# A change to a kernel

A Trainium2 kernel in raw Bass. Each change is traced through the code before it is run; then its result is given, and at the end why.

## The inputs

The reference program's inputs, by name, type and shape:

~~~text
x: float32 [2, 2048, 512]
ctx_1024: float32 [2, 128, 512]
mask_BxS2_ik0: int32 [2, 128]
g_xattn: float32 [1]
g_ffn: float32 [1]
L0_xattn_w_q: float32 [512, 512]
L0_xattn_w_kv: float32 [512, 1024]
L0_xattn_w_proj: float32 [512, 512]
L0_xattn_b_proj: float32 [512]
L0_xattn_g_x: float32 [512]
L0_xattn_b_x: float32 [512]
L0_xattn_g_kv: float32 [512]
L0_xattn_b_kv: float32 [512]
L0_ffn_ln_gamma: float32 [512]
L0_ffn_ln_beta: float32 [512]
L0_ffn_fc1_q: int32 [512, 2048]
L0_ffn_fc1_scales: float32 [4, 2048]
L0_ffn_fc1_bias: float32 [2048]
L0_ffn_fc2_q: int32 [2048, 512]
L0_ffn_fc2_scales: float32 [16, 512]
L0_ffn_fc2_bias: float32 [512]
~~~

## The kernel

This version passes the check below. Parts that the changes do not touch are left out, as marked.

~~~python
from contextlib import ExitStack
import numpy as np
import concourse.bass as bass
from concourse import mybir
F32 = mybir.dt.float32
F32R = mybir.dt.float32r
F16 = mybir.dt.float16
BF16 = mybir.dt.bfloat16
I32 = mybir.dt.int32
ALU = mybir.AluOpType
ACT = mybir.ActivationFunctionType
AX = mybir.AxisListType
P = 128
HEAD = 32
HG = P // HEAD
CHUNK = 512
EPS = 1e-5
FILL = -1e9
def after(eng, semaphore, count):
    if not isinstance(count, int) or count > 0:
        eng.wait_ge(semaphore, count)
def build(nc, x, ctx, mask, g_xattn, g_ffn, w_q, w_kv, w_proj, b_proj, g_x, b_x, g_kv, b_kv,
          ln_gamma, ln_beta, fc1_q, fc1_scales, fc1_bias, fc2_q, fc2_scales, fc2_bias, out):
    B, S, D = x.shape
    KEYS = ctx.shape[1]
    F = fc1_q.shape[1]
    KB = D // P
    FB = F // P
    TT = CHUNK // P
    NCHUNK = B * S // CHUNK
    SCALE = HEAD ** -0.5
    assert B == 2 and KEYS == P and KB == HG and FB % 4 == 0 and NCHUNK % 2 == 0
# ... lines 33 to 42 left out
    with ExitStack() as whole:
        def sb(name, shape, dt, scope=whole):
            return scope.enter_context(nc.sbuf_tensor(name, shape, dt))
# ... lines 46 to 55 left out
        with ExitStack() as attn:
# ... lines 57 to 60 left out
            k_hi, k_lo = (ab(n, [P, B, KB, HG, KEYS], F32R) for n in ("k_hi", "k_lo"))
            v_parts = [ab(f"v{n}", [P, B, D], BF16) for n in range(3)]
            fill_col = ab("fill_col", [P, B], F32)
            minus_row = ab("minus_row", [P, HG, KEYS], F32R)
            ones16 = ab("ones16", [P, HEAD], BF16)
            bp_rows = ab("bp_rows", [P, D], F32)
            max_row = [ab(f"max_row{n}", [P, CHUNK], F32R) for n in range(2)]
# ... lines 68 to 70 left out
def setup(nc, env):
    g = env.get
    (ctx, mask, w_q, w_kv, w_proj, b_proj, ident, cols, gates, half_gate, expo, b2_rows, k_hi, k_lo, v_parts,
     fill_col, minus_row, ones16, bp_rows, max_row) = (g(n) for n in (
         "ctx", "mask", "w_q", "w_kv", "w_proj", "b_proj", "ident", "cols", "gates", "half_gate", "expo",
         "b2_rows", "k_hi", "k_lo", "v_parts", "fill_col", "minus_row", "ones16", "bp_rows", "max_row"))
    B, D, KB, FB, KEYS, TT = (g(n) for n in ("B", "D", "KB", "FB", "KEYS", "TT"))
# ... lines 78 to 80 left out
    with ExitStack() as scope:
        def sb(name, shape, dt):
            return scope.enter_context(nc.sbuf_tensor(name, shape, dt))
# ... lines 84 to 105 left out
        minus_f = sb("minus_f", [P, HG, KEYS], F32)
# ... lines 107 to 133 left out
        def _(act):
# ... lines 135 to 147 left out
            for k in range(KB):
                act.wait_ge(ctx_turned, k + 1)
                nc.scalar.activation(ctx_t[:, k, :], ps[k % 2][:, 0:B * KEYS], ACT.Identity,
                                     bias=bkv_c[:, k:k + 1], scale=gkv_c[:, k:k + 1]).then_inc(ctx_t_ready, 1)
# ... lines 152 to 154 left out
        def _(pool):
# ... lines 156 to 173 left out
            link(nc.gpsimd.affine_select(out=minus_f[:, :, :], in_=minus_f[:, :, :], compare_op=ALU.not_equal,
                                         fill=-1.0, base=0, pattern=[[-1, HG], [0, KEYS]], channel_multiplier=1))
            nc.gpsimd.tensor_copy(minus_row[:, :, :], minus_f[:, :, :])
            pool.wait_ge(act_step, 1)
            for k in range(KB):
                nc.gpsimd.tensor_tensor(g("wq_lo")[:, k, :], wq_raw[:, k, :], g("wq_hi")[:, k, :].bitcast(F32), ALU.subtract)
# ... lines 180 to 205 left out
        def _(dve):
# ... lines 207 to 210 left out
                dve.wait_ge(dve_step, done[0])
            nc.vector.memset(k_hi[:, :, :, :, :].bitcast(F32), 0.0)
            link(nc.vector.memset(k_lo[:, :, :, :, :].bitcast(F32), 0.0))
            dve.wait_ge(ctx_loaded, 16)
            for b in range(B):
                last = nc.vector.bn_stats(stats[:, b, :], ctx_sb[:, b, :])
            link(last)
            for b in range(B):
                last = nc.vector.bn_aggr(mean_var[:, b, :], stats[:, b, :])
            last.then_inc(ctx_stats, 1)
            dve.wait_ge(ctx_rstd, 1)
            for b in range(B):
                last = nc.vector.tensor_scalar(ctx_n[:, b, :], ctx_sb[:, b, :], mean_var[:, b, 0:1], rstd[:, b:b + 1],
                                               ALU.subtract, ALU.mult)
            last.then_inc(ctx_normed, 1)
            dve.wait_ge(vec_t, 1)
            nc.vector.tensor_copy(cols[:, :], ps_cols[:, 0:NV]).then_inc(cols_ready, 1)
            dve.wait_ge(mask_loaded, 16 * (1 + B))
            nc.vector.tensor_scalar(masked[:, :], mask_rows[:, :], 0.0, None, ALU.is_equal)
            link(nc.vector.tensor_scalar(valid[:, :], mask_rows[:, :], 0.0, None, ALU.not_equal))
            link(nc.vector.reduce_sum(n_valid[:, :], valid[:, :].rearrange("p (b k) -> p b k", b=B), AX.X))
            nc.vector.tensor_scalar(some_valid[:, :], n_valid[:, :], 1.0, None, ALU.min)
            link(nc.vector.tensor_scalar(divisor[:, :], n_valid[:, :], 1.0, None, ALU.max))
            link(nc.vector.reciprocal(inv_divisor[:, :], divisor[:, :]))
            link(nc.vector.tensor_scalar(fill_a[:, :], mask_col[:, :], 0.0, FILL, ALU.is_equal, ALU.mult))
            nc.vector.tensor_tensor(fill_col[:, :], fill_a[:, :], some_valid[:, :], ALU.mult)
            dve.wait_ge(tanh_ready, 2)
            dve.wait_ge(wp_loaded, 16)
            link(nc.vector.tensor_scalar(wp_raw[:, :, :], wp_raw[:, :, :], gates[:, 0:1], None, ALU.mult))
            link(nc.vector.tensor_copy(g("wp_hi")[:, :, :], wp_raw[:, :, :]))
            nc.vector.tensor_tensor(g("wp_lo")[:, :, :], wp_raw[:, :, :], g("wp_hi")[:, :, :].bitcast(F32), ALU.subtract)
            dve.wait_ge(bias_loaded, 32)
            nc.vector.tensor_scalar(bp_rows[:, :], bp_rows[:, :], gates[:, 0:1], None, ALU.mult)
            nc.vector.tensor_scalar(b2_rows[:, :], b2_rows[:, :], half_gate[:, :], None, ALU.mult)
            for m in range(KB):
                dve.wait_ge(k_done, m + 1)
                last = nc.vector.tensor_tensor(k_masked[:, m, :], ps_k[m][:, 0:B * KEYS], valid[:, :], ALU.mult)
            link(last)
            link(nc.vector.reduce_sum(k_sum[:, :, :], k_masked[:, :, :].rearrange("p m (b k) -> p m b k", b=B), AX.X))
            for b in range(B):
                last = nc.vector.tensor_scalar(k_mean[:, :, b], k_sum[:, :, b], inv_divisor[:, b:b + 1], None, ALU.mult)
            link(last)
            for m in range(KB):
                for b in range(B):
                    keys = slice(b * KEYS, (b + 1) * KEYS)
                    last = nc.vector.scalar_tensor_tensor(
                        out=k_full[:, m, b, :], in0=masked[:, keys], scalar=k_mean[:, m, b:b + 1],
                        in1=k_masked[:, m, keys], op0=ALU.mult, op1=ALU.add)
            link(last)
            for b in range(B):
                for j in range(HG):
                    at = slice(HEAD * j, HEAD * (j + 1))
                    last = nc.vector.tensor_copy(k_hi[at, b, :, j, :], k_full[at, :, b, :])
            link(last)
            for b in range(B):
                for j in range(HG):
                    at = slice(HEAD * j, HEAD * (j + 1))
                    nc.vector.tensor_tensor(k_lo[at, b, :, j, :], k_full[at, :, b, :], k_hi[at, b, :, j, :].bitcast(F32),
                                            ALU.subtract)
            for b in range(B):
                dve.wait_ge(v_done, b + 1)
                link(nc.vector.tensor_copy(v_parts[0][:, b, :], ps_v[b][:, :]))
                link(nc.vector.tensor_tensor(v_rest[:, b, :], ps_v[b][:, :], v_parts[0][:, b, :], ALU.subtract))
                link(nc.vector.tensor_copy(v_parts[1][:, b, :], v_rest[:, b, :]))
                nc.vector.tensor_tensor(v_parts[2][:, b, :], v_rest[:, b, :], v_parts[1][:, b, :], ALU.subtract)
def split_product(nc, out, stationary, moving):
    n = len(stationary)
    for k, ((s_hi, s_lo), (m_hi, m_lo)) in enumerate(zip(stationary, moving)):
        nc.tensor.matmul(out, s_hi, m_hi, start=(k == 0), stop=False)
        nc.tensor.matmul(out, s_hi, m_lo, start=False, stop=False)
        last = nc.tensor.matmul(out, s_lo, m_hi, start=False, stop=(k == n - 1))
    return last
def attention(nc, env):
    g = env.get
    eps, pause = g("eps"), g("pause")
    (wq_hi, wq_lo, wp_hi, wp_lo, k_hi, k_lo, v_parts, fill_col, minus_row, ones16, bp_rows, max_row, ident, expo,
     gx_c, bx_c, x_chunks, x_tiles, x1_tiles) = (g(n) for n in (
         "wq_hi", "wq_lo", "wp_hi", "wp_lo", "k_hi", "k_lo", "v_parts", "fill_col", "minus_row", "ones16", "bp_rows",
         "max_row", "ident", "expo", "gx_c", "bx_c", "x_chunks", "x_tiles", "x1_tiles"))
    B, D, KB, TT, KEYS, NCHUNK, SCALE = (g(n) for n in ("B", "D", "KB", "TT", "KEYS", "NCHUNK", "SCALE"))
# ... lines 291 to 297 stand in the diff
        def sem(name):
            return scope.enter_context(nc.semaphore(name))
        x_in = sb("x_in", [P, TT, D], F32)
        x_norm = sb("x_norm", [P, TT, D], F32)
        xt_f = [sb(f"xt_f{n}", [P, CHUNK], F32) for n in range(2)]
        xt_hi = [sb(f"xt_hi{n}", [P, KB, CHUNK], F32R) for n in range(2)]
        xt_lo = [sb(f"xt_lo{n}", [P, KB, CHUNK], F32R) for n in range(2)]
        q_f = [sb(f"q_f{n}", [P, CHUNK], F32) for n in range(2)]
# ... lines 306 to 312 stand in the diff
        o_f = [sb(f"o_f{n}", [P, CHUNK], F32) for n in range(2)]
        o_hi = [sb(f"o_hi{n}", [P, KB, CHUNK], F32R) for n in range(2)]
        o_lo = [sb(f"o_lo{n}", [P, KB, CHUNK], F32R) for n in range(2)]
        x_res = [sb(f"x_res{n}", [P, D], F32) for n in range(2)]
        x1_out = [sb(f"x1_out{n}", [P, D], F32) for n in range(2)]
        stats = sb("x_stats", [P, TT, 6], F32)
        mean_var = sb("x_mean_var", [P, TT, 2], F32)
        ln_a, ln_r1, ln_b, ln_c, ln_r2, ln_r = (sb(n, [P, TT], F32) for n in
                                                ("ln_a", "ln_r1", "ln_b", "ln_c", "ln_r2", "ln_r"))
        def psum(name):
            return scope.enter_context(nc.psum_tensor(name, [P, 512], F32))
        ps_max = [psum("ps_max0"), psum("ps_max1")]
        ps_s = [psum("ps_s0"), psum("ps_s1")]
        ps_o, ps_den = psum("ps_o"), psum("ps_den")
        ps_qm = psum("ps_qm")
        ps_xp = psum("ps_xp")
        x_loaded = sem("x_loaded")
        res_loaded = [sem("res_loaded0"), sem("res_loaded1")]
        x1_stored = [sem("x1_stored0"), sem("x1_stored1")]
        (stats_some, stats_ready, ln_step, rstd_ready, norm_ready, xt_turned, xt_f_ready, xt_hi_ready, xt_lo_ready,
         q_done, q_f_ready, q_hi_ready, q_lo_ready, max_done, max_taken, max_turned, max_row_ready, s_done,
         p_f_ready, p_hi_ready, p_lo_dve, p_lo_pool, pv_done, den_inv, o_f_ready, o_hi_ready, o_lo_ready,
         proj_done, x1_ready, res_biased) = (sem(n) for n in (
             "stats_some", "stats_ready", "ln_step", "rstd_ready", "norm_ready", "xt_turned", "xt_f_ready",
             "xt_hi_ready", "xt_lo_ready", "q_done", "q_f_ready", "q_hi_ready", "q_lo_ready", "max_done",
             "max_taken", "max_turned", "max_row_ready", "s_done", "p_f_ready", "p_hi_ready", "p_lo_dve",
             "p_lo_pool", "pv_done", "den_inv", "o_f_ready", "o_hi_ready", "o_lo_ready", "proj_done", "x1_ready",
             "res_biased"))
        def real(i, k, n):
            return not isinstance(i, int) or 0 <= PER * i + k < n
        def every_step(eng, step):
            for k in range(FIRST, PER):
                step(0, k)
            with eng.Fori(1, LOOPS - 1) as i:
                for k in range(PER):
                    step(i, k)
            for k in range(LAST - PER * (LOOPS - 1)):
                step(LOOPS - 1, k)
        block = scope.enter_context(nc.Block())
        @block.sync
        def _(sp):
            def load_x(i, c):
                if real(i, KB * c, UNITS):
                    n = 2 * i + c
                    source = x_chunks[c % 2, i + c // 2, :, :, :]
                    sp.lower_val(source.offset * 4)
                    after(sp, norm_ready, TT * n)
                    sp.dma_start(x_in[:, :, :], source).then_inc(x_loaded, 16)
            def step(i, k):
                if k % KB == 0:
                    load_x(i, k // KB + 2)
                tile = k - 4
                if real(i, tile, UNITS):
                    c, t = tile // KB, tile % KB
                    source = x_tiles[c % 2, i + c // 2, t, :, :]
                    sp.lower_val(source.offset * 4)
                    after(sp, x1_ready, PER * i + tile - 1)
                    sp.dma_start(x_res[t % 2][:, :], source).then_inc(res_loaded[t % 2], 16)
                tile = k - 5
                if real(i, tile, UNITS):
                    c, t = tile // KB, tile % KB
                    target = x1_tiles[c % 2, i + c // 2, t, :, :]
                    sp.lower_val(target.offset * 4)
                    after(sp, x1_ready, PER * i + tile + 1)
                    sp.dma_start(target, x1_out[t % 2][:, :]).then_inc(x1_stored[t % 2], 16)
            load_x(0, 0)
            every_step(sp, step)
            for s in x1_stored:
                sp.wait_ge(s, 16 * UNITS // 2)
        @block.tensor
        def _(pe):
            def queries(i, k):
                v, c, m = PER * i + k, (k // KB) % 2, k % KB
                after(pe, xt_hi_ready, KB * (v // KB + 1) if isinstance(i, int) else KB * (2 * i + k // KB + 1))
                after(pe, xt_lo_ready, KB * (v // KB + 1) if isinstance(i, int) else KB * (2 * i + k // KB + 1))
                after(pe, q_f_ready, v)
                after(pe, max_row_ready, v - 1)
# ... lines 390 to 399 stand in the diff
                                     start=True, stop=True).then_inc(max_done, 1)
            def turn_maxima(i, k):
                v = PER * i + k
                after(pe, max_taken, TT * (v + 1))
                after(pe, q_f_ready, v + 2 if real(i, k + 1, UNITS) else v + 1)
                after(pe, max_row_ready, v)
                for t in range(TT):
                    last = nc.tensor.transpose(ps_qm[0:HG, t * P:(t + 1) * P], maxima[k % 2][:, t, :], ident[:, :])
                last.then_inc(max_turned, 1)
            def scores(i, k, j):
                v, b, m = PER * i + k, (k // KB) % 2, k % KB
                if j == 0:
                    after(pe, q_lo_ready, v + 1)
                    after(pe, max_row_ready, v + 1)
                after(pe, p_hi_ready, HG * v + j - 1)
                to = ps_s[j % 2][:, :]
                nc.tensor.matmul(to, k_hi[:, b, m, j, :], q_hi[k % 4][:, :], start=True, stop=False)
                nc.tensor.matmul(to, k_hi[:, b, m, j, :], q_lo[k % 4][:, :], start=False, stop=False)
                nc.tensor.matmul(to, k_lo[:, b, m, j, :], q_hi[k % 4][:, :], start=False, stop=False)
                nc.tensor.matmul(to, minus_row[:, j, :], max_row[k % 2][:, :], start=False, stop=True).then_inc(s_done, 1)
            def weighted_values(i, k):
                v, b, m = PER * i + k, (k // KB) % 2, k % KB
                after(pe, p_hi_ready, HG * (v + 1))
                after(pe, p_lo_dve, (HG - 1) * (v + 1))
                after(pe, p_lo_pool, v + 1)
                after(pe, o_f_ready, v)
                terms = [(v_parts[0], p_hi), (v_parts[1], p_hi), (v_parts[2], p_hi), (v_parts[0], p_lo), (v_parts[1], p_lo)]
                for n, (part, probs) in enumerate(terms):
                    for j in range(HG):
                        h = HG * m + j
                        nc.tensor.matmul(ps_o[HEAD * j:HEAD * (j + 1), :], part[:, b, h * HEAD:(h + 1) * HEAD], probs[j][:, :],
                                         start=(n == 0), stop=(n == len(terms) - 1))
                for n, probs in enumerate((p_hi, p_lo)):
                    for j in range(HG):
# ... lines 434 to 446 stand in the diff
            def project(i, k):
                tile, c, t = PER * i + k, (k // KB) % 2, k % KB
                chunk = 2 * i + k // KB
# ... lines 450 to 457 stand in the diff
            def step(i, k):
# ... lines 459 to 481 stand in the diff
            def take_queries(i, k):
                v = PER * i + k
                after(act, q_done, v + 1)
                after(act, q_hi_ready, v - 1)
                after(act, q_lo_ready, v - 1)
                nc.scalar.activation(q_f[k % 2][:, :], ps_qm[:, :], ACT.Identity, scale=SCALE).then_inc(q_f_ready, 1)
# ... lines 488 to 504 stand in the diff
                nc.scalar.activation(xt_f[n % 2][:, :], ps_xp[:, :], ACT.Identity, bias=bx_c[:, n:n + 1],
                                     scale=gx_c[:, n:n + 1]).then_inc(xt_f_ready, 1)
            def take_maxima(i, k):
                v = PER * i + k
                after(act, max_turned, v + 1)
                after(act, s_done, HG * (v - 1))
                nc.scalar.copy(max_row[k % 2][0:HG, :], ps_qm[0:HG, :]).then_inc(max_row_ready, 1)
            def outputs_hi(i, k):
                v, c, m = PER * i + k, (k // KB) % 2, k % KB
                after(act, o_f_ready, v + 1)
                after(act, proj_done, KB * (2 * i + k // KB - 1))
                nc.scalar.copy(o_hi[c][:, m, :], o_f[k % 2][:, :]).then_inc(o_hi_ready, 1)
# ... lines 517 to 536 stand in the diff
            def queries_hi(i, k):
                v = PER * i + k
                after(dve, q_f_ready, v + 1)
                after(dve, s_done, HG * (v - 3))
                nc.vector.tensor_copy(q_hi[k % 4][:, :], q_f[k % 2][:, :]).then_inc(q_hi_ready, 1)
            def take_max(i, k):
                v = PER * i + k
                after(dve, max_turned, v - 1)
                for t in range(TT):
# ... lines 546 to 555 stand in the diff
                nc.vector.tensor_tensor(o_f[k % 2][:, :], ps_o[:, :], inv_den[:, :], ALU.mult).then_inc(o_f_ready, 1)
            def probabilities_lo(i, k, j):
# ... lines 558 to 569 stand in the diff
                tile = PER * i + k
                after(dve, proj_done, tile + 1)
                after(dve, res_biased, tile + 1)
                if real(i, k - 2, UNITS):
                    after(dve, x1_stored[k % 2], 8 * (tile - k % 2))
                nc.vector.tensor_tensor(x1_out[k % 2][:, :], ps_xp[:, :], x_res[k % 2][:, :], ALU.add).then_inc(x1_ready, 1)
            def row_stats(i, c):
                if not real(i, KB * c, UNITS):
                    return
                chunk = 2 * i + c
                after(dve, x_loaded, 16 * (chunk + 1))
                for t in range(TT):
                    nc.vector.bn_stats(stats[:, t, :], x_in[:, t, :]).then_inc(stats_some, 1)
                after(dve, rstd_ready, chunk)
                after(dve, stats_some, TT * (chunk + 1))
                nc.vector.memset(pause[:, :], 0.0)
                for t in range(TT):
                    last = nc.vector.bn_aggr(mean_var[:, t, :], stats[:, t, :])
                last.then_inc(stats_ready, 1)
            def normalise_rows(i, c):
                if not real(i, KB * c, UNITS):
                    return
                chunk = 2 * i + c
                after(dve, rstd_ready, chunk + 1)
                after(dve, stats_ready, chunk + 1)
                after(dve, xt_turned, KB * chunk)
                for t in range(TT):
# ... lines 597 to 622 stand in the diff
        def _(pool):
            def queries_lo(i, k):
                v = PER * i + k
                after(pool, q_hi_ready, v + 1)
                after(pool, s_done, HG * (v - 3))
                nc.gpsimd.tensor_tensor(q_lo[k % 4][:, :], q_f[k % 2][:, :], q_hi[k % 4][:, :].bitcast(F32),
                                        ALU.subtract).then_inc(q_lo_ready, 1)
            def bias_residual(i, k):
                tile = PER * i + k
                after(pool, res_loaded[k % 2], 8 * (tile - k % 2) + 16)
                nc.gpsimd.tensor_tensor(x_res[k % 2][:, :], x_res[k % 2][:, :], bp_rows[:, :], ALU.add).then_inc(res_biased, 1)
            def outputs_lo(i, k):
                v, c, m = PER * i + k, (k // KB) % 2, k % KB
                after(pool, o_hi_ready, v + 1)
# ... lines 637 to 647 stand in the diff
            def probabilities_lo(i, k, j):
# ... lines 649 to 655 stand in the diff
                chunk = 2 * i + c
                after(pool, stats_ready, chunk + 1)
                after(pool, norm_ready, TT * chunk)
                var = mean_var[:, :, 1]
                nc.gpsimd.tensor_tensor(ln_a[:, :], var, eps[:, :], ALU.add).then_inc(ln_step, 1)
                after(pool, ln_step, 6 * chunk + 1)
                nc.gpsimd.tensor_tensor(ln_r1[:, :], ln_a[:, :], expo[:, 0, :], ALU.pow).then_inc(ln_step, 1)
                after(pool, ln_step, 6 * chunk + 2)
                nc.gpsimd.tensor_tensor(ln_b[:, :], var, ln_r1[:, :], ALU.mult).then_inc(ln_step, 1)
                after(pool, ln_step, 6 * chunk + 3)
                nc.gpsimd.tensor_tensor(ln_c[:, :], ln_b[:, :], ln_r1[:, :], ALU.mult).then_inc(ln_step, 1)
                after(pool, ln_step, 6 * chunk + 4)
                nc.gpsimd.tensor_tensor(ln_a[:, :], ln_c[:, :], eps[:, :], ALU.add).then_inc(ln_step, 1)
                after(pool, ln_step, 6 * chunk + 5)
                nc.gpsimd.tensor_tensor(ln_r2[:, :], ln_a[:, :], expo[:, 0, :], ALU.pow).then_inc(ln_step, 1)
                after(pool, ln_step, 6 * chunk + 6)
                nc.gpsimd.tensor_tensor(ln_r[:, :], ln_r1[:, :], ln_r2[:, :], ALU.mult).then_inc(rstd_ready, 1)
# ... lines 673 to 689 stand in the diff
    g = env.get
    eps, pause = g("eps"), g("pause")
    (gates, half_gate, expo, b2_rows, ident, lng_c, lnb_c, b1_c, x1_chunks, out_tiles, fc1_q, fc1_scales, fc2_q,
     fc2_scales) = (g(n) for n in (
         "gates", "half_gate", "expo", "b2_rows", "ident", "lng_c", "lnb_c", "b1_c", "x1_chunks", "out_tiles",
         "fc1_q", "fc1_scales", "fc2_q", "fc2_scales"))
    B, D, F, KB, FB, TT, NCHUNK = (g(n) for n in ("B", "D", "F", "KB", "FB", "TT", "NCHUNK"))
    LAG = 2
    PER = 2 * FB
    STEPS = NCHUNK * FB
    LOOPS = STEPS // PER
    with ExitStack() as scope:
        def sb(name, shape, dt):
            return scope.enter_context(nc.sbuf_tensor(name, shape, dt))
        def sem(name):
            return scope.enter_context(nc.semaphore(name))
        w1_hi, w1_lo = sb("w1_hi", [P, KB, F], F32R), sb("w1_lo", [P, KB, F], F32R)
        w2_hi, w2_lo = sb("w2_hi", [P, FB, D], F32R), sb("w2_lo", [P, FB, D], F32R)
        dequantise(nc, env, w1_hi, w1_lo, w2_hi, w2_lo)
        x1 = [sb(f"x1_{n}", [P, TT, D], F32) for n in range(2)]
        x1_norm = sb("x1_norm", [P, TT, D], F32)
        ht_f = [sb(f"ht_f{n}", [P, CHUNK], F32) for n in range(2)]
        ht_hi = [sb(f"ht_hi{n}", [P, KB, CHUNK], F32R) for n in range(2)]
        ht_lo = [sb(f"ht_lo{n}", [P, KB, CHUNK], F32R) for n in range(2)]
        y_f = [sb(f"y_f{n}", [P, CHUNK], F32) for n in range(2)]
        y_hi = [sb(f"y_hi{n}", [P, CHUNK], F32R) for n in range(4)]
        y_lo = [sb(f"y_lo{n}", [P, CHUNK], F32R) for n in range(4)]
        out_sb = [sb(f"out_sb{n}", [P, D], F32) for n in range(2)]
        stats = sb("y_stats", [P, TT, 6], F32)
        mean_var = sb("y_mean_var", [P, TT, 2], F32)
        ln_a, ln_r1, ln_b, ln_c, ln_r2, ln_s2, ln_r, u_scale = (
            sb(n, [P, TT], F32) for n in ("fa", "fr1", "fb", "fc", "fr2", "fs2", "fr", "u_scale"))
        def psum(name):
            return scope.enter_context(nc.psum_tensor(name, [P, 512], F32))
        ps_y = [psum("ps_y0"), psum("ps_y1")]
        ps_h = [psum("ps_h0"), psum("ps_h1")]
        ps_z = [psum(f"ps_z{t}") for t in range(TT)]
        x1_loaded = [sem("x1_loaded0"), sem("x1_loaded1")]
        out_stored = [sem("out_stored0"), sem("out_stored1")]
        (stats_some, stats_ready, ln_step, scales_ready, norm_ready, sum_ready, base_ready, h_turned, h_f_ready,
         h_hi_ready, h_lo_ready, y_done, y_f_ready, y_hi_ready, y_lo_ready, z_used, z_done, out_ready) = (
            sem(n) for n in ("f_stats_some", "f_stats_ready", "f_ln_step", "f_scales_ready", "f_norm_ready",
                             "sum_ready", "base_ready", "h_turned", "h_f_ready", "h_hi_ready", "h_lo_ready", "y_done",
                             "y_f_ready", "y_hi_ready", "y_lo_ready", "z_used", "z_done", "out_ready"))
        def every_step(eng, step):
            for k in range(-FB, PER):
                step(0, k)
            with eng.Fori(1, LOOPS - 1) as i:
                for k in range(PER):
                    step(i, k)
            for k in range(PER + LAG + 1):
                step(LOOPS - 1, k)
        def real(i, k):
            return not isinstance(i, int) or 0 <= PER * i + k < STEPS
        LOAD, STATS, SCALES, NORM, TURN, BASE = 3, 5, 6, 7, 10, 14
        EVACUATE = LAG
        block = scope.enter_context(nc.Block())
        @block.sync
        def _(sp):
            def step(i, k):
                c, f = k // FB, k % FB
                if f == LOAD and real(i, FB * (c + 1)):
                    chunk = 2 * i + c + 1
                    source = x1_chunks[(c + 1) % 2, i + (c + 1) // 2, :, :, :]
                    sp.lower_val(source.offset * 4)
                    after(sp, out_ready, TT * (chunk - 1))
                    sp.dma_start(x1[(c + 1) % 2][:, :, :], source)\
                        .then_inc(x1_loaded[(c + 1) % 2], 16)
                if f == EVACUATE and real(i, FB * (c - 1)):
                    for t in range(TT):
                        target = out_tiles[(c - 1) % 2, i + (c - 1) // 2, t, :, :]
                        sp.lower_val(target.offset * 4)
                        after(sp, out_ready, TT * (2 * i + c - 1) + t + 1)
                        sp.dma_start(target, out_sb[t % 2][:, :])\
                            .then_inc(out_stored[t % 2], 16)
            every_step(sp, step)
            for s in out_stored:
                sp.wait_ge(s, 16 * TT // 2 * NCHUNK)
        @block.tensor
        def _(pe):
            def hidden(i, k):
                s, c, f = PER * i + k, (k // FB) % 2, k % FB
# ... lines 772 to 778 left out
            def sums(i, k):
                s, f = PER * i + k, k % FB
# ... lines 781 to 791 left out
            def turn_h(i, c, n):
# ... lines 793 to 795 left out
                after(pe, norm_ready, TT * (chunk + 1))
# ... lines 797 to 809 left out
        def _(act):
            def step(i, k):
                if real(i, k):
                    s, f = PER * i + k, k % FB
# ... lines 814 to 816 left out
                    nc.scalar.activation(y_f[f % 2][:, :], ps_y[f % 2][:, :], ACT.Silu, bias=b1_c[:, f:f + 1]).then_inc(y_f_ready, 1)
                if TURN <= k % FB < TURN + KB and real(i, FB * (k // FB + 1)):
                    n = k % FB - TURN
                    job = KB * (2 * i + k // FB + 1) + n
                    after(act, h_turned, job + 1)
                    after(act, h_hi_ready, job - 1)
                    after(act, h_lo_ready, job - 1)
                    nc.scalar.activation(ht_f[n % 2][:, :], ps_h[n % 2][:, :], ACT.Identity, bias=lnb_c[:, n:n + 1],
# ... lines 825 to 827 left out
        def _(dve):
            def split_hidden(i, k):
                s, f = PER * i + k, k % FB
# ... lines 831 to 834 left out
                nc.vector.tensor_tensor(y_lo[f % 4][:, :], y_f[f % 2][:, :], y_hi[f % 4][:, :].bitcast(F32),
                                        ALU.subtract).then_inc(y_lo_ready, 1)
            def split_h(i, c, n):
# ... lines 838 to 842 left out
                nc.vector.tensor_tensor(ht_lo[c % 2][:, n, :], ht_f[n % 2][:, :], ht_hi[c % 2][:, n, :].bitcast(F32),
                                        ALU.subtract).then_inc(h_lo_ready, 1)
# ... lines 845 to 852 left out
            def step(i, k):
# ... lines 854 to 872 left out
                if f == NORM:
# ... lines 874 to 876 left out
                    for t in range(TT):
                        nc.vector.tensor_scalar(x1_norm[:, t, :], x1[b][:, t, :], mean_var[:, t, 0:1], ln_r[:, t:t + 1],
                                                ALU.subtract, ALU.mult).then_inc(norm_ready, 1)
                if TURN <= f < TURN + KB:
                    split_h(i, c + 1, f - TURN)
                if f == BASE:
                    for t in range(TT):
                        after(dve, norm_ready, TT * chunk + t + 1)
# ... lines 885 to 888 left out
        def _(pool):
            def step(i, k):
# ... lines 891 to 894 left out
                if f == SCALES:
                    after(pool, stats_ready, chunk + 1)
                    after(pool, norm_ready, TT * chunk)
# ... lines 898 to 920 left out
def dequantise(nc, env, w1_hi, w1_lo, w2_hi, w2_lo):
# ... lines 922 to 924 left out
    D, F, KB, FB = (g(n) for n in ("D", "F", "KB", "FB"))
    NB = FB // 4
    with ExitStack() as scope:
# ... lines 928 to 952 left out
        def _(dve):
            for n in range(pieces):
# ... lines 955 to 961 left out
                if n < KB:
                    nc.vector.tensor_tensor(lo[n], w_f[n % 2][:, :], hi[n].bitcast(F32), ALU.subtract).then_inc(lo_ready, 1)
                else:
                    nc.vector.scalar_tensor_tensor(out=lo[n], in0=w_f[n % 2][:, :], scalar=half_gate[:, :], in1=hi[n].bitcast(F32),
                                                   op0=ALU.mult, op1=ALU.subtract).then_inc(lo_ready, 1)
# ... lines 967 to 991 left out
~~~

## The check

Each version is built for the chip and then run in the instruction-level simulator with its race detector on. The run must end, and the outputs must be finite and agree with the reference within bounds. A version can fail by a data race, a semaphore race, a deadlock, NaN or inf, wrong values, a read of memory that it has not written, or a refusal by the build. The simulator fills memory that was never written with NaN and refuses most reads of bytes that still belong to an earlier tile.

## Change 1, to the kernel above

~~~diff
--- before.py
+++ after.py
@@ -291,7 +291,8 @@
     UNITS = NCHUNK * KB
     PER = 2 * KB
     LOOPS = UNITS // PER
-    FIRST, LAST = -6, UNITS + 5
+    AHEAD = KB + 2
+    FIRST, LAST = -2 * KB, UNITS + 5
     with ExitStack() as scope:
         def sb(name, shape, dt):
             return scope.enter_context(nc.sbuf_tensor(name, shape, dt))
@@ -306,7 +307,7 @@
         q_hi = [sb(f"q_hi{n}", [P, CHUNK], F32R) for n in range(4)]
         q_lo = [sb(f"q_lo{n}", [P, CHUNK], F32R) for n in range(4)]
         maxima = [sb(f"maxima{n}", [P, TT, HG], F32) for n in range(2)]
-        p_f = [sb(f"p_f{n}", [P, CHUNK], F32) for n in range(2)]
+        p_f = [sb(f"p_f{n}", [P, CHUNK], F32) for n in range(HG)]
         p_hi = [sb(f"p_hi{n}", [P, CHUNK], F16) for n in range(HG)]
         p_lo = [sb(f"p_lo{n}", [P, CHUNK], F16) for n in range(HG)]
         inv_den = sb("inv_den", [P, CHUNK], F32)
@@ -390,10 +391,10 @@
                 block = slice(m * P, (m + 1) * P)
                 split_product(nc, ps_qm[:, :], [(wq_hi[:, n, block], wq_lo[:, n, block]) for n in range(KB)],
                               [(xt_hi[c][:, n, :], xt_lo[c][:, n, :]) for n in range(KB)]).then_inc(q_done, 1)
-            def scores_for_max(i, k):
+            def scores_for_max(i, k, tiles):
                 v, b, m = PER * i + k, (k // KB) % 2, k % KB
                 after(pe, q_hi_ready, v + 1)
-                for t in range(TT):
+                for t in tiles:
                     after(pe, max_taken, TT * v + t - 1)
                     nc.tensor.matmul(ps_max[t % 2][:, :], q_hi[k % 4][:, t * P:(t + 1) * P],
                                      k_hi[:, b, m, :, :].rearrange("p j n -> p (j n)"),
@@ -434,13 +435,11 @@
                         last = nc.tensor.matmul(ps_den[HEAD * j:HEAD * (j + 1), :], ones16[:, :], probs[j][:, :],
                                                 start=(n == 0), stop=(n == 1))
                 last.then_inc(pv_done, 1)
-            def turn_x(i, c, n):
-                if not real(i, KB * c, UNITS):
-                    return
-                chunk = 2 * i + c
-                after(pe, norm_ready, TT * (chunk + 1))
-                after(pe, xt_f_ready, KB * chunk + n)
-                after(pe, x1_ready, KB * (chunk - 1) + n // 2 - 5 + n % 2)
+            def turn_x(i, k):
+                job, n = PER * i + k, k % KB
+                after(pe, norm_ready, TT * (2 * i + k // KB + 1))
+                after(pe, xt_f_ready, job)
+                after(pe, x1_ready, job - AHEAD - 5)
                 for t in range(TT):
                     last = nc.tensor.transpose(ps_xp[:, t * P:(t + 1) * P], x_norm[:, t, n * P:(n + 1) * P], ident[:, :])
                 last.then_inc(xt_turned, 1)
@@ -450,8 +449,8 @@
                 after(pe, o_hi_ready, KB * (chunk + 1))
                 after(pe, o_lo_ready, KB * (chunk + 1))
                 after(pe, x1_ready, tile)
-                turned = KB * (chunk + 2) + (3, 4, 4, 5)[t]
-                after(pe, xt_f_ready, min(turned, KB * NCHUNK) if isinstance(i, int) else turned)
+                turned = tile + 5 + AHEAD + 1
+                after(pe, xt_f_ready, min(turned, UNITS) if isinstance(i, int) else turned)
                 tokens = slice(t * P, (t + 1) * P)
                 split_product(nc, ps_xp[:, :], [(o_hi[c][:, n, tokens], o_lo[c][:, n, tokens]) for n in range(KB)],
                               [(wp_hi[:, n, :], wp_lo[:, n, :]) for n in range(KB)]).then_inc(proj_done, 1)
@@ -459,23 +458,20 @@
                 if real(i, k + 2, UNITS):
                     queries(i, k + 2)
                 if real(i, k + 1, UNITS):
-                    scores_for_max(i, k + 1)
+                    scores_for_max(i, k + 1, (0, 1))
+                if real(i, k + AHEAD, UNITS):
+                    turn_x(i, k + AHEAD)
+                if real(i, k + 1, UNITS):
+                    scores_for_max(i, k + 1, (2, 3))
                 if real(i, k - 1, UNITS):
                     weighted_values(i, k - 1)
                 if real(i, k, UNITS):
-                    scores(i, k, 0)
-                    scores(i, k, 1)
-                if k % KB in (0, 1):
-                    turn_x(i, k // KB + 1, 2 * (k % KB))
+                    for j in range(HG):
+                        scores(i, k, j)
+                if real(i, k + 1, UNITS):
+                    turn_maxima(i, k + 1)
                 if real(i, k - 5, UNITS):
                     project(i, k - 5)
-                if real(i, k, UNITS):
-                    scores(i, k, 2)
-                    scores(i, k, 3)
-                if k % KB in (0, 1):
-                    turn_x(i, k // KB + 1, 2 * (k % KB) + 1)
-                if real(i, k + 1, UNITS):
-                    turn_maxima(i, k + 1)
             every_step(pe, step)
         @block.scalar
         def _(act):
@@ -488,17 +484,15 @@
             def probabilities(i, k, j):
                 v, b = PER * i + k, (k // KB) % 2
                 after(act, s_done, HG * v + j + 1)
-                if j == 1:
+                if j == HG - 1:
                     after(act, p_lo_pool, v)
                 else:
-                    after(act, p_lo_dve, (HG - 1) * v + {0: 0, 2: 1, 3: 2}[j])
-                nc.scalar.activation(p_f[j % 2][:, :], ps_s[j % 2][:, :], ACT.Exp, bias=fill_col[:, b:b + 1]).then_inc(p_f_ready, 1)
+                    after(act, p_lo_dve, (HG - 1) * (v - 1) + j + 1)
+                nc.scalar.activation(p_f[j][:, :], ps_s[j % 2][:, :], ACT.Exp, bias=fill_col[:, b:b + 1]).then_inc(p_f_ready, 1)
                 after(act, pv_done, v)
                 nc.scalar.activation(p_hi[j][:, :], ps_s[j % 2][:, :], ACT.Exp, bias=fill_col[:, b:b + 1]).then_inc(p_hi_ready, 1)
-            def take_x(i, c, n):
-                if not real(i, KB * c, UNITS):
-                    return
-                job = KB * (2 * i + c) + n
+            def take_x(i, k):
+                job, n = PER * i + k, k % KB
                 after(act, xt_turned, job + 1)
                 after(act, xt_hi_ready, job - 1)
                 after(act, xt_lo_ready, job - 1)
@@ -517,20 +511,15 @@
             def step(i, k):
                 if real(i, k + 2, UNITS):
                     take_queries(i, k + 2)
+                if real(i, k + AHEAD, UNITS):
+                    take_x(i, k + AHEAD)
                 if real(i, k, UNITS):
-                    probabilities(i, k, 0)
-                    probabilities(i, k, 1)
+                    for j in range(HG):
+                        probabilities(i, k, j)
+                if real(i, k + 1, UNITS):
+                    take_maxima(i, k + 1)
                 if real(i, k - 1, UNITS):
                     outputs_hi(i, k - 1)
-                if k % KB in (0, 1):
-                    take_x(i, k // KB + 1, 2 * (k % KB))
-                if real(i, k, UNITS):
-                    probabilities(i, k, 2)
-                    probabilities(i, k, 3)
-                if k % KB in (0, 1):
-                    take_x(i, k // KB + 1, 2 * (k % KB) + 1)
-                if real(i, k + 1, UNITS):
-                    take_maxima(i, k + 1)
             every_step(act, step)
         @block.vector
         def _(dve):
@@ -546,10 +535,13 @@
                     after(dve, max_done, TT * v + t + 1)
                     nc.vector.reduce_max(maxima[k % 2][:, t, :], ps_max[t % 2][:, :].rearrange("p (j n) -> p j n", j=HG),
                                          AX.X).then_inc(max_taken, 1)
+            def invert_sums(i, k):
+                v = PER * i + k
+                after(dve, pv_done, v + 1)
+                after(dve, o_f_ready, v)
+                nc.vector.reciprocal(inv_den[:, :], ps_den[:, :]).then_inc(den_inv, 1)
             def normalise(i, k):
                 v = PER * i + k
-                after(dve, pv_done, v + 1)
-                nc.vector.reciprocal(inv_den[:, :], ps_den[:, :]).then_inc(den_inv, 1)
                 after(dve, o_hi_ready, v - 1)
                 after(dve, o_lo_ready, v - 1)
                 after(dve, den_inv, v + 1)
@@ -558,12 +550,10 @@
                 v = PER * i + k
                 after(dve, p_f_ready, HG * v + j + 1)
                 after(dve, p_hi_ready, HG * v + j + 1)
-                nc.vector.tensor_tensor(p_lo[j][:, :], p_f[j % 2][:, :], p_hi[j][:, :], ALU.subtract).then_inc(p_lo_dve, 1)
-            def x_hi(i, c, n):
-                if not real(i, KB * c, UNITS):
-                    return
-                chunk = 2 * i + c
-                after(dve, xt_f_ready, KB * chunk + n + 1)
+                nc.vector.tensor_tensor(p_lo[j][:, :], p_f[j][:, :], p_hi[j][:, :], ALU.subtract).then_inc(p_lo_dve, 1)
+            def x_hi(i, k):
+                c, n, chunk = k // KB, k % KB, 2 * i + k // KB
+                after(dve, xt_f_ready, PER * i + k + 1)
                 after(dve, q_done, KB * (chunk - 1))
                 nc.vector.tensor_copy(xt_hi[c % 2][:, n, :], xt_f[n % 2][:, :]).then_inc(xt_hi_ready, 1)
             def add_residual(i, k):
@@ -597,26 +587,24 @@
                     nc.vector.tensor_scalar(x_norm[:, t, :], x_in[:, t, :], mean_var[:, t, 0:1], ln_r[:, t:t + 1],
                                             ALU.subtract, ALU.mult).then_inc(norm_ready, 1)
             def step(i, k):
+                if real(i, k + 1, UNITS):
+                    take_max(i, k + 1)
                 if real(i, k + 2, UNITS):
                     queries_hi(i, k + 2)
-                if real(i, k + 1, UNITS):
-                    take_max(i, k + 1)
+                if real(i, k + AHEAD, UNITS):
+                    x_hi(i, k + AHEAD)
+                if real(i, k - 1, UNITS):
+                    invert_sums(i, k - 1)
+                if real(i, k, UNITS):
+                    for j in range(HG - 1):
+                        probabilities_lo(i, k, j)
                 if real(i, k - 1, UNITS):
                     normalise(i, k - 1)
-                if real(i, k, UNITS):
-                    probabilities_lo(i, k, 0)
-                    probabilities_lo(i, k, 1)
-                if k % KB in (0, 1):
-                    x_hi(i, k // KB + 1, 2 * (k % KB))
                 if real(i, k - 5, UNITS):
                     add_residual(i, k - 5)
-                if real(i, k, UNITS):
-                    probabilities_lo(i, k, 2)
-                if k % KB in (0, 1):
-                    x_hi(i, k // KB + 1, 2 * (k % KB) + 1)
-                if k % KB == 2:
+                if k % KB == 0:
                     row_stats(i, k // KB + 2)
-                if k % KB == 3:
+                if k % KB == 1:
                     normalise_rows(i, k // KB + 2)
             every_step(dve, step)
         @block.gpsimd
@@ -637,11 +625,9 @@
                 after(pool, proj_done, KB * (2 * i + k // KB - 1))
                 nc.gpsimd.tensor_tensor(o_lo[c][:, m, :], o_f[k % 2][:, :], o_hi[c][:, m, :].bitcast(F32),
                                         ALU.subtract).then_inc(o_lo_ready, 1)
-            def x_lo(i, c, n):
-                if not real(i, KB * c, UNITS):
-                    return
-                chunk = 2 * i + c
-                after(pool, xt_hi_ready, KB * chunk + n + 1)
+            def x_lo(i, k):
+                c, n, chunk = k // KB, k % KB, 2 * i + k // KB
+                after(pool, xt_hi_ready, PER * i + k + 1)
                 after(pool, q_done, KB * (chunk - 1))
                 nc.gpsimd.tensor_tensor(xt_lo[c % 2][:, n, :], xt_f[n % 2][:, :], xt_hi[c % 2][:, n, :].bitcast(F32),
                                         ALU.subtract).then_inc(xt_lo_ready, 1)
@@ -649,7 +635,7 @@
                 v = PER * i + k
                 after(pool, p_f_ready, HG * v + j + 1)
                 after(pool, p_hi_ready, HG * v + j + 1)
-                nc.gpsimd.tensor_tensor(p_lo[j][:, :], p_f[j % 2][:, :], p_hi[j][:, :], ALU.subtract).then_inc(p_lo_pool, 1)
+                nc.gpsimd.tensor_tensor(p_lo[j][:, :], p_f[j][:, :], p_hi[j][:, :], ALU.subtract).then_inc(p_lo_pool, 1)
             def row_scales(i, c):
                 if not real(i, KB * c, UNITS):
                     return
@@ -673,17 +659,15 @@
             def step(i, k):
                 if real(i, k + 2, UNITS):
                     queries_lo(i, k + 2)
-                if real(i, k - 1, UNITS):
-                    outputs_lo(i, k - 1)
-                if k % KB in (0, 1):
-                    x_lo(i, k // KB + 1, 2 * (k % KB))
+                if real(i, k + AHEAD, UNITS):
+                    x_lo(i, k + AHEAD)
                 if real(i, k - 5, UNITS):
                     bias_residual(i, k - 5)
                 if real(i, k, UNITS):
-                    probabilities_lo(i, k, 3)
-                if k % KB in (0, 1):
-                    x_lo(i, k // KB + 1, 2 * (k % KB) + 1)
-                if k % KB == 2:
+                    probabilities_lo(i, k, HG - 1)
+                if real(i, k - 1, UNITS):
+                    outputs_lo(i, k - 1)
+                if k % KB == 0:
                     row_scales(i, k // KB + 2)
             every_step(pool, step)
 def feed_forward(nc, env):
~~~

### Trace

1. Hunks in order, with KB = HG = TT = 4, PER = 8 and UNITS = 4·NCHUNK.
 - Prologue: adds `AHEAD = KB + 2` = 6; `FIRST` goes from -6 to `-2 * KB` = -8.
 - `p_f`: two buffers become four (plus 4 KiB per partition).
 - PE `scores_for_max`: takes a list of tiles (ps_max, `max_taken`).
 - PE `turn_x(i, k)`: one job per step, ps_xp, new counts on `norm_ready`, `xt_f_ready`, `x1_ready`.
 - PE `project`: new count on `xt_f_ready`. PE `step`: reordered.
 - ACT `probabilities`: `p_f[j]`, new `p_lo_dve` count. `take_x` and `step` are rewritten.
 - DVE: `invert_sums` split from `normalise`; `p_f[j]`; `x_hi(i, k)`; `step` reordered; row statistics move from residue 2 to 0, row normalisation from 3 to 1.
 - Pool: `x_lo(i, k)`, `p_f[j]`, `step` reordered, `row_scales` moves to residue 0.
 - The sync block has no hunk, although it is driven by the same `every_step`.

2. New `FIRST`: `for k in range(FIRST, PER): step(0, k)` now runs k = -8, -7, -6, ... on every engine. DVE at k = -8 calls `row_stats(0, 0)`, and at k = -7 `normalise_rows(0, 0)`. At k = -6, `real(0, 0, UNITS)` lets `turn_x(0, 0)` run. Chunk 1 has its statistics at k = -4 and is normalised at -3; its first turn, job 4, is at k = -2. The compute side therefore starts in a consistent order.

3. Does the unchanged sync queue agree with k = -8? Its code is `load_x(0, 0)` followed by `every_step(sp, step)`, and its step begins `if k % KB == 0: load_x(i, k // KB + 2)`. Formerly the first multiple of 4 in the range was -4, giving chunk 1. Now k = -8 satisfies `-8 % 4 == 0`, and `-8 // 4 + 2` = 0, so `load_x(0, 0)` runs a second time. Inside it, `real(0, 0, UNITS)` is true, n = 0, and `after(sp, norm_ready, 0)` emits no wait, because `after` skips an integer count of 0. Two identical `sp.dma_start(x_in[:, :, :], source).then_inc(x_loaded, 16)` are issued back to back.

4. Is the pair ordered by its shared queue? The Trainium skill's DMA page says that two DMAs through the same engine or queue are not ordered as to their writes, and that the issuing engine must wait on the first one's completion semaphore before it issues a dependent DMA. No such wait stands between them. Both write all of `x_in`, so the second write has nothing that orders it after the first.

5. Readers next. `row_stats(0, 0)` waits for `x_loaded` at 16 × 1 and issues `bn_stats` on `x_in`. That count can be met while the other load is still writing, and its sixteen increments can come from a mixture of the two transfers. The skill's DMA page warns of exactly this for two DMAs in flight on one semaphore. So there is a read against an unordered write, and also an ambiguous wait.

6. The surplus of 16 persists. Chunk 1's load (k = -4) waits for `norm_ready` at 4. `row_stats(0, 1)` wants `x_loaded` at 32, which the duplicate alone supplies. DVE may read `x_in` still holding chunk 0 while chunk 1 is arriving; every later chunk is one load ahead of its data likewise. Identical data in the duplicate thus does not make the fault harmless.

7. ps_xp under the new rate: PE step k issues `turn_x(k+6)`, which waits for `x1_ready` at job - 11 = k - 5, so tile k-6 has been taken. `project(k-5)` waits for `xt_f_ready` at k - 5 + 5 + 6 + 1 = k + 7, so job k+6 has been taken. In the tail it is capped at UNITS. The bank alternates with a wait each way.

8. Do queries see complete rows? `queries(k+2)` at k = 2 is unit 4 and needs `xt_hi_ready` and `xt_lo_ready` at 8; job 7 is issued at k = 1. In the loop, the greatest job is 8(LOOPS-2) + 13, below UNITS. `x_hi` for job 8 waits for `q_done` at 4, long issued. These hold.

9. x_norm: at k = 1 `normalise_rows` for chunk 2 waits for `xt_turned` at 8; job 7 is turned by PE at k = 1, and `x_hi` of that job precedes it on DVE. Job 8 at k = 2 needs `norm_ready` at 12. No cycle appears.

10. `p_f[j]`: for j < 3 ACT waits for `p_lo_dve` at 3(v-1) + j + 1, which is the previous unit's read of that same buffer. For j = 3 it waits for `p_lo_pool` at v. Could PE stall here? `scores(i, k, 2)` needs `p_hi_ready` at 4v + 1, after j = 0 of that unit; ACT's `pv_done` wait at v is fed by `weighted_values(k-1)`, issued before those scores. The chain advances.

11. `invert_sums` at step k waits for `pv_done` of unit k-1 and `o_f_ready` at v, which protects `inv_den`. The next write of ps_den, in `weighted_values(k)`, waits for `o_f_ready` at k, reached after `normalise(k-1)`, which itself waits for `den_inv`. ps_max stays guarded by `max_taken` at 4v + t - 1 for either half of the tiles; `take_max(k+1)` now precedes `queries_hi(k+2)`, but its products need only q_hi of the previous step.

12. Space: `p_f` grows by 4 KiB; some allocations are left out, so no total is formed. The feed-forward tiles printed are comparably large, and nothing printed shows a refusal.

13. Ranking. The duplicate load at k = -8 is met before any compute, and it is issued on every schedule. The earliest conflict is the pair of unordered DMA writes to `x_in`, then `bn_stats` reading under the second write. The ambiguous wait on `x_loaded` is the nearest rival, reached only when DVE waits. Stale values for chunk 1 come later. The forecast is a data race on `x_in`.

Verdict before the run: it fails with a data race (chance of passing: 4 in 100).

### Result

The version failed with a data race.

~~~text
RaceCondition: Single-core race (core 0)
WRITE(x_in) without proper synchronization with prior op WRITE(x_in) that updates x_loaded to 16, but this WRITE only waited on x_loaded >= 0. Both are SDMA packets (numbered per (queue, engine) ring, over the whole run, in the order their producers registered them): prior is packets on HWDGE queue of SP (qSPDynamicHW) engines 0,1,2,3,4,5,6,7,8,9,10,11,12,13,14,15 (#10 on engine 0); current is packets on HWDGE queue of SP (qSPDynamicHW) engines 0,1,2,3,4,5,6,7,8,9,10,11,12,13,14,15 (#11 on engine 0): same ring (engine 0), but no packet from #10 up to (not including) #11 carries DMB or WB, and  [cut]
Prior Instruction I-274 :  SP DMACopy out=[dt.float32@x_in_set:[[2048, 128], [512, 4], [1, 512]]] in=[dt.float32@in_x_set:[[512, 128], [65536, 4], [1, 512]]] queue=qSPDynamicHW mode=Copy oob_is_err=True cce_op=AluOpType.bypass single_packet=False ant_dge_precooked=True  update:S[x_loaded]+=16
Current Instruction I-275 :  SP DMACopy out=[dt.float32@x_in_set:[[2048, 128], [512, 4], [1, 512]]] in=[dt.float32@in_x_set:[[512, 128], [65536, 4], [1, 512]]] queue=qSPDynamicHW mode=Copy oob_is_err=True cce_op=AluOpType.bypass single_packet=False ant_dge_precooked=True  update:S[x_loaded]+=16
~~~

## Trying a fix

Steps 3 and 4 already found this. I-274 is the prior and I-275 the current write of x_in: load_x(0, 0) before every_step, then the same call at k = -8, whose norm_ready count is 0. Both add 16 to x_loaded. The message is cut after "DMB or WB, and". Only one call may stay; the stepped one matches row_stats.

~~~diff
--- before.py
+++ after.py
@@ -377,5 +377,4 @@
                     after(sp, x1_ready, PER * i + tile + 1)
                     sp.dma_start(target, x1_out[t % 2][:, :]).then_inc(x1_stored[t % 2], 16)
-            load_x(0, 0)
             every_step(sp, step)
             for s in x1_stored:
~~~

Chunk 0 is now loaded once, at k = -8, chunk 1 at k = -4 after norm_ready reaches 4, and each chunk adds 16 to x_loaded once, as row_stats counts. No tile or buffer is added. The remaining risk is a fault that the early stop hid: the ps_xp alternation, the p_f counts or a wait cycle in the reordered steps. Their counts recount as consistent, with producers a step ahead, so a pass is likely. Chance of passing: 91 in 100.

The patched version passed the check.

The patched code issues one load of `x_in` per chunk, and the check found no fault in the reordered steps; the patched version was not run on a chip. The patch cures the fault and gives up neither an overlap nor a part of the change. "with producers a step ahead" is false in general: `project(i, k - 5)` waits for `xt_f_ready` at k + 7, which `take_x(i, k + AHEAD)` supplies in the same step. No hunk was tested alone.

## Why change 1 failed

The rule that decides rests on the Trainium skill's DMA page: two DMAs on one queue are not ordered in their writes, so a second that writes the same bytes must be issued only once the first is known to be complete, as after a wait for its completion count, by the issuing engine itself or through a chain of waits, as `norm_ready` gives for the later chunks. Before the change `FIRST` was -6, so the first multiple of 4 was -4, which gave chunk 1. The explicit call was then the one load of chunk 0.

A chip could be harmed too (not run): the surplus in `x_loaded` lets chunk 1's statistics come from chunk 0's rows, as step 6 has it.

The trace in hindsight. Step 1 is wrong in one detail: in `turn_x` the counts on `norm_ready` and `xt_f_ready` are only rewritten and keep their values, and only the count on `x1_ready` is new. In step 8, "long issued" says too much: `q_done` at 4 comes from `queries(i, k + 2)` at k = 1, one step before `x_hi` for job 8; the wait itself holds. Step 3 decided the case by running the new first trip on the sync block, which has no hunk, and step 4 named the pair that the run reported.

The second faults, the mixed wait in step 5 and the surplus of 16 in step 6, have the same source. The patched version has neither, since one load of chunk 0 remains.

The patched version's pass supports steps 7 to 11 in the simulator only. Step 12 leaned on left-out allocations; the pass shows that the build finds the space.

To carry over. When the first trip of a loop shared by several engines moves earlier, run the new trips on every engine's step, those without a hunk included, and check that work issued by hand before the loop is not issued again inside it.
